# A change to a kernel

A Trainium2 kernel in raw Bass. Each change is traced through the code before it is run; then its result is given, and at the end why.

## The kernel

This version passes the check below. Lines that stand in the diff are not repeated here, as marked.

~~~python
from contextlib import ExitStack
import concourse.bass as bass
from concourse import mybir
P = 128
ALU = mybir.AluOpType
ACT = mybir.ActivationFunctionType
F32 = mybir.dt.float32
I32 = mybir.dt.int32
# ... lines 9 to 15 stand in the diff
    N = F + 1
    H1, H2 = w1.shape[1], w2.shape[1]
    M1, M2 = H1 // P, H2 // P
    L2 = M1 * M2
# ... lines 20 to 43 stand in the diff
    KT = 8
# ... lines 45 to 53 stand in the diff
            return ctx.enter_context(nc.sbuf_tensor(name, shape, dt))
        def ps(name, shape):
            return ctx.enter_context(nc.psum_tensor(name, shape, F32))
        def sem(name):
            return ctx.enter_context(nc.semaphore(name))
# ... lines 59 to 65 stand in the diff
        x_lo = sb("x_lo", [P, JG + 1, R], F32R)
        w_hi = sb("w_hi", [P, JG + 1, H1], F32R)
        w_lo = sb("w_lo", [P, JG + 1, H1], F32R)
        w2_sb = sb("w2_sb", [P, M1, H2])
        w3_sb = sb("w3_sb", [P, M2])
        b1_sb = sb("b1_sb", [P, M1])
        b2_sb = sb("b2_sb", [P, M2])
        h1_sb = sb("h1_sb", [P, M1, R])
        h2_sb = sb("h2_sb", [P, M2, R])
        y_sb = sb("y_sb", [P, B // P])
        y_rows = sb("y_rows", [B // P, P])
        ids_all = h1_sb[:, 0:2, :].rearrange("p m r -> p (m r)")[:, 0:B // P * F].bitcast(I32).rearrange(
            "p (t f) -> p t f", f=F)
# ... lines 79 to 102 stand in the diff
        h2_ps = ps("h2_ps", [P, M2, R])
        ids_ps = ps("ids_ps", [P, 512])
        fetch_ps = ps("fetch_ps", [P, 512])
        ones_set = sem("ones_set")
        ident_made = sem("ident_made")
        picks_zero = sem("picks_zero")
        picks_made = sem("picks_made")
# ... lines 110 to 120 stand in the diff
        dense_w_in = sem("dense_w_in")
        mlp_w_in = sem("mlp_w_in")
        dense_w_sum = sem("dense_w_sum")
        x_hi_made = sem("x_hi_made")
        x_lo_made = sem("x_lo_made")
        idx_in = [sem(f"idx_in{v}") for v in range(4)]
        dense_in = [sem(f"dense_in{u}") for u in range(2)]
        gathered = [[sem(f"gathered{u}_{k}") for k in range(NG)] for u in range(2)]
        tiles_begun = sem("tiles_begun")
        transposed = sem("transposed")
        vecs_by_act = sem("vecs_by_act")
        vecs_by_dve = sem("vecs_by_dve")
        ids_spread = sem("ids_spread")
        compared = sem("compared")
        onehot_used = sem("onehot_used")
        fetched = sem("fetched")
# ... lines 137 to 142 stand in the diff
        relu2_done = sem("relu2_done")
        y_done = sem("y_done")
        y_kept = sem("y_kept")
        y_turned = sem("y_turned")
        y_ready = sem("y_ready")
# ... lines 148 to 155 stand in the diff
                step((i, 1), (i, 0))
                step((i + 1, 0), (i, 1))
            last_step(PASSES - 1)
        def columns(i, r):
            if isinstance(i, int) and i == PASSES - 1 and r > 0:
                return slice((r - 1) * P, r * P)
            return slice(0, R)
        def h1_half(half, spare):
            return fetch_ps[:].rearrange("p (m r) -> p m r", r=R) if spare and half else h1_ps
        block = ctx.enter_context(nc.Block())
        @block.sync
        def _(sp):
            def load_idx(i, v):
                sp.dma_start(idx[v][:], ids[bass.ds(i * (4 * P) + v * P, P), :]).then_inc(idx_in[v], 16)
            def load_dense(i, v):
                u = v % 2
                sp.dma_start(rows[u][:, 0, :], dense[bass.ds(i * (4 * P) + v * P, P), :]).then_inc(dense_in[u], 16)
            load_idx(0, 0)
            sp.dma_start(ids_all, ids.rearrange("(t p) f -> p t f", p=P)).then_inc(ids_in, 16)
            for v in range(1, 4):
                load_idx(0, v)
            for v in range(2):
# ... lines 178 to 198 stand in the diff
                load_dense(*((i, v + 2) if v < 2 else (i + 1, v - 2)))
                if more:
                    load_idx(i + 1, v)
            with sp.Fori(0, PASSES - 1) as i:
                for v in range(4):
                    refill(i, v, True)
            for v in range(2):
                refill(PASSES - 1, v, False)
            sp.wait_ge(y_ready, 1)
            sp.dma_start(out.rearrange("(t p) o -> t (p o)", p=P), y_rows[:]).then_inc(out_written, 16)
            sp.wait_ge(out_written, 16)
        @block.gpsimd
# ... lines 211 to 223 stand in the diff
            pool.affine_select(out=ident[:], in_=ones[:], compare_op=ALU.is_equal, fill=0.0, base=0,
                               pattern=[[-1, P]], channel_multiplier=1).then_inc(ident_made, 1)
            pool.wait_ge(picks_zero, 1)
            pool.affine_select(out=pick_f, in_=pick_f, compare_op=ALU.not_equal, fill=1.0, base=0,
                               pattern=[[-1, X], [0, P]], channel_multiplier=1).then_inc(picks_made, 1)
            with pool.Fori(0, PASSES) as i:
                for v in range(4):
                    pool.wait_ge(idx_in[v], i * 16 + 16)
                    pool.wait_ge(transposed, i * (4 * NG) + groups_of(v - 1))
                    pool.sem_inc(tiles_begun, 1)
                    gather_tile(v)
        @block.tensor
        def _(pe):
            def transpose_rows(i, v, ks=range(NG), after=lambda k: None):
                u = v % 2
                for k in ks:
                    group = groups[k]
                    kk = v * NG + k
                    n_gathers = len([f for f in group if f])
                    pe.wait_ge(gathered[u][k], i * (32 * n_gathers) + (v // 2 + 1) * 16 * n_gathers)
                    if k == 0:
# ... lines 245 to 252 stand in the diff
            def dots(i, v):
                end = (v + 1) * NG
                vs = vecs[v // 2][:, v % 2]
                pe.wait_ge(vecs_by_act, i * (2 * NG) + (end + 1) // 2 + 1)
                pe.wait_ge(vecs_by_dve, i * (2 * NG) + end // 2 + 1)
                if v % 2 == 0:
                    pe.wait_ge(fetched, i * (2 * X) + (v // 2 + 1) * X)
                if not (isinstance(i, int) and i == 0 and v == 0):
                    pe.wait_ge(inter_by_act, i * (4 * NA) + v * NA)
# ... lines 262 to 292 stand in the diff
                tiles = i * 4 + (r + 1) * 2 if cols == slice(0, R) else i * 4 + r + 2
                bank = h1_half(half, spare)
                for n in some:
                    m, at = divmod(n, 3 * (JG + 1))
# ... lines 297 to 302 stand in the diff
                        pe.wait_ge(fetched, ROUNDS * X)
                    elif n == 0:
                        pe.wait_ge(relu1_done, i * (2 * M1) + r * M1 + M1 // 2)
                    if n == 2 * (JG + 1) and half == 0:
                        pe.wait_ge(x_lo_made, tiles)
                    if at < 2 * (JG + 1):
                        jj, w, x = at // 2, (w_hi, w_lo)[at % 2], x_hi
                    else:
                        jj, w, x = at - 2 * (JG + 1), w_hi, x_lo
                    last = pe.matmul(bank[:, m, cols], w[:, jj, c0:c0 + P], x[:, jj, cols],
                                     start=(at == 0), stop=(at == 3 * (JG + 1) - 1))
                    if n == L1 - 1:
                        last.then_inc(h1_done, 1)
            def layer2(i, r, some):
                cols = columns(i, r)
                for n in some:
                    m, k = n // M1, n % M1
                    if n == 0:
                        pe.wait_ge(relu1_done, i * (2 * M1) + (r + 1) * M1)
                    last = pe.matmul(h2_ps[:, m, cols], w2_sb[:, k, m * P:(m + 1) * P],
                                     h1_sb[:, k, cols], start=(k == 0), stop=(k == M1 - 1))
                    if n == L2 - 1:
                        last.then_inc(h2_done, 1)
            def layer3(i, r):
                pe.wait_ge(relu2_done, i * (2 * M2) + (r + 1) * M2)
                cols = columns(i, r)
                for t in range(cols.start // P, cols.stop // P):
                    for k in range(M2):
                        last = pe.matmul(h1_ps[:, 0, t:t + 1], h2_sb[:, k, t * P:(t + 1) * P], w3_sb[:, k:k + 1],
                                         start=(k == 0), stop=(k == M2 - 1))
                last.then_inc(y_done, 1)
            pe.sem_inc(transposed, groups_of(0))
            pe.wait_ge(ident_made, 1)
            pe.wait_ge(ids_cast, X)
            for n, bank in enumerate((vec_ps[0], vec_ps[1], ids_ps, fetch_ps)):
                for t in range(4):
                    last = pe.transpose(bank[0:X, t * P:(t + 1) * P], ids_f[:, 4 * n + t, :], ident[:])
                last.then_inc(ids_turned, 1)
            pe.wait_ge(ids_ready, 4)
            pe.wait_ge(picks_cast, 1)
            def fetch_first(items_):
# ... lines 344 to 350 stand in the diff
                i, r = now
                v = r * 2
                if prev:
                    spread_ids(i * 2 + r + 1, 0)
# ... lines 355 to 437 stand in the diff
                        copy_vecs(act, nc.scalar.copy, i, v, k, vecs_by_act)
# ... lines 439 to 448 stand in the diff
                act.wait_ge(inter_by_dve, i * (4 * ND) + (v + 1) * ND)
                nc.scalar.copy(x_hi[:, :, (v % 2) * P:(v % 2 + 1) * P], inter[:]).then_inc(x_hi_made, 1)
# ... lines 451 to 456 stand in the diff
                        k = what * (M1 // 2) + m
                        nc.scalar.activation(h1_sb[:, k, cols], bank[:, m, cols], ACT.Relu,
                                             bias=b1_sb[:, k:k + 1]).then_inc(relu1_done, 1)
                else:
                    act.wait_ge(h2_done, i * 2 + r + 1)
                    for m in range(M2):
                        nc.scalar.activation(h2_sb[:, m, cols], h2_ps[:, m, cols], ACT.Relu,
                                             bias=b2_sb[:, m:m + 1]).then_inc(relu2_done, 1)
# ... lines 465 to 497 stand in the diff
                take_products(i, 2)
                rectify(i, 0, 1)
                split_input(i, 2)
# ... lines 501 to 529 stand in the diff
            for k, f in enumerate(SPREAD):
                dve.tensor_copy(ids_f[:, :, k], ids_all[:, :, f - 1]).then_inc(ids_cast, 1)
            dve.wait_ge(rows_counted, 1)
            dve.tensor_copy(row_of[:], row_of_i[:]).then_inc(rows_cast, 1)
            dve.wait_ge(picks_made, 1)
            dve.tensor_copy(pick[:], pick_f).then_inc(picks_cast, 1)
# ... lines 536 to 543 stand in the diff
                dve.tensor_tensor(piece(n, False), staged_piece(n), piece(n, True).bitcast(F32),
                                  ALU.subtract).then_inc(lo_made, 1)
# ... lines 546 to 571 stand in the diff
                dve.tensor_tensor(x_lo[:, :, mine], inter[:], x_hi[:, :, mine].bitcast(F32),
                                  ALU.subtract).then_inc(x_lo_made, 1)
            def keep_y(i, r):
                dve.wait_ge(y_done, i * 2 + r + 1)
                cols = columns(i, r)
                a, n = cols.start // P, (cols.stop - cols.start) // P
                at = i * 4 + r * 2 if n > 1 else i * 4 + 2 + a
                dve.tensor_copy(y_sb[:, bass.ds(at, n)], h1_ps[:, 0, a:a + n]).then_inc(y_kept, 1)
            def step(now, prev):
                i, r = now
# ... lines 582 to 619 stand in the diff
            dve.wait_ge(y_turned, 1)
# ... lines 621 to 636 stand in the diff
    import concourse.bacc as bacc
    from concourse.bass_utils import run_bass_kernel_spmd
    nc = bacc.Bacc("TRN2", target_bir_lowering=False, num_devices=1)
    given = {name: np.ascontiguousarray(inputs[name]) for name in INPUTS}
    given["W_top1_laid"] = lay_out_w1(given["W_top1"])
    arrays, aps = {}, {}
    for name, a in given.items():
        arrays[f"in_{name}"] = a
        aps[name] = nc.dram_tensor(f"in_{name}", a.shape, mybir.dt.from_np(a.dtype), kind="ExternalInput").ap()
    batch = aps["r_dense_features"].shape[0]
    out = nc.dram_tensor("out", (batch, 1), F32, kind="ExternalOutput").ap()
    dlrm_tower(nc, aps["r_dense_features"], aps["ids"], [aps[t] for t in TABLES], aps["W_top1"],
               aps["W_top1_laid"], aps["b_top1"], aps["W_top2"], aps["b_top2"], aps["W_top3"], out)
    r = run_bass_kernel_spmd(nc, [arrays], core_ids=[0])
    return r.results[0]["out"]
~~~

## The check

Each version is built for the chip and then run in the instruction-level simulator with its race detector on. The run must end, and the outputs must be finite and agree with the reference within bounds. A version can fail by a data race, a semaphore race, a deadlock, NaN or inf, wrong values, a read of memory that it has not written, or a refusal by the build. The simulator fills memory that was never written with NaN and refuses most reads of bytes that still belong to an earlier tile. The race detector takes semaphore waits and drains, with what follows from them, as order. Queue order serves between TensorE's matmuls and transposes, except in the row-tile case below; on another engine it does not order a compute instruction's write after an earlier compute instruction's read, whatever the distance. It also counts as data races, when nothing orders them, two engines on one PSUM bank and 32-partition quadrant, reads included; two matmuls from different row tiles of one tiling mode into one bank and quadrant; and two Pool instructions in which different Q7 cores both read or both write the same 16 partitions, the cores being counted from each operand's start partition. A wait on an engine's compute instruction covers its earlier compute instructions. Most reads of SBUF or PSUM bytes last written under another tensor's name are refused, padding included.

## Change 1, to the kernel above

~~~diff
--- before.py
+++ after.py
@@ -9,7 +9,9 @@
 F16 = mybir.dt.float16
 U32 = mybir.dt.uint32
 F32R = mybir.dt.float32r
-SPREAD = (5, 6, 9, 24, 26)
+VECTORS = 27
+SPREAD = (5, 6, 9, 14, 18, 24, 26)
+ORDER = [f for f in range(VECTORS) if f not in SPREAD] + list(SPREAD)
 def dlrm_tower(nc, dense, ids, tables, w1, w1_laid, b1, w2, b2, w3, out):
     B, D = dense.shape
     F = len(tables)
@@ -20,24 +22,19 @@
     PAIRS = N * (N - 1) // 2
     R = 2 * P
     ROUNDS = B // R
-    assert D == P and B % (2 * R) == 0 and w1.shape[0] == 2 * D + PAIRS
+    assert D == P and B % (2 * R) == 0 and w1.shape[0] == 2 * D + PAIRS and N == VECTORS
     PASSES = ROUNDS // 2
     Q = 4
     QS = P // Q
-    J = N - 1
-    JG = -(-J // Q)
-    jcount = [min(JG, J - g * JG) for g in range(Q)]
+    COLS = 15
+    JG = -(-COLS // Q)
+    count = [min(JG, COLS - g * JG) for g in range(Q)]
+    SECOND = 14
+    merged = [(max(1, g * JG), min(12, g * JG + JG - 1) - max(1, g * JG) + 1) for g in range(Q)]
     HALF = QS // 2
-    ACT_Q = 3
-    NA, ND = ACT_Q * Q + 1, (Q - ACT_Q) * Q
-    rest = [f for f in range(N) if f not in SPREAD]
-    groups = []
-    for f in rest:
-        g = groups[-1] if groups else None
-        if g and len(g) < 4 and (len(g) == 1 or f - g[-1] == g[1] - g[0]):
-            g.append(f)
-        else:
-            groups.append([f])
+    NA, ND = Q * Q + 1, Q * Q
+    NR = N - len(SPREAD)
+    groups = [list(range(a, min(a + 4, NR))) for a in range(0, NR, 4)]
     NG = len(groups)
     X = len(SPREAD)
     V = tables[SPREAD[0] - 1].shape[0]
@@ -45,9 +42,10 @@
     KP = V // KT
     assert V == KP * KT and KP <= P and all(tables[f - 1].shape[0] == V for f in SPREAD)
     KH = KT // 2
-    EARLY = 3
-    ITEM_AFTER = 4
-    assert X == 5
+    EARLY = 5
+    IN_TILE, BEFORE_DOTS, AFTER_LAYER1, AFTER_LAYER2, AFTER_LAYER3, LAST = [0], [1], [2, 3], [4], [5], [6]
+    ITEM_AFTER = 2
+    assert X == 7
     L1 = M1 // 2 * 3 * (JG + 1)
     with ExitStack() as ctx:
         def sb(name, shape, dt=F32):
@@ -59,7 +57,7 @@
         ident = sb("ident", [P, P])
         ones = sb("ones", [P, P])
         idx = [sb(f"idx{v}", [P, F], I32) for v in range(4)]
-        rows = [sb(f"rows{u}", [P, len(rest), D]) for u in range(2)]
+        rows = [sb(f"rows{u}", [P, NR, D]) for u in range(2)]
         vecs = [sb(f"vecs{s}", [P, 2, P, N]) for s in range(2)]
         inter = sb("inter", [P, JG + 1, P])
         x_hi = sb("x_hi", [P, JG + 1, R], F32R)
@@ -79,24 +77,37 @@
         w_dense2 = sb("w_dense2", [P, H1])
         ids_f = w_dense2[:, 0:B // P * X].rearrange("p (t k) -> p t k", k=X)
         ids_t = sb("ids_t", [X, B], F16)
-        pick_f = inter[0:X, 0:X, :]
+        pick_f = vecs[0][:].rearrange("p t b n -> p (t b n)")[0:X, 0:X * P].rearrange(
+            "p (k q) -> p k q", q=P)
         pick = sb("pick", [X, X, P], F16)
         row_of_i = sb("row_of_i", [P, KT], I32)
         row_of = sb("row_of", [P, KT])
-        stage = [sb(f"stage{s}", [P, KT * D]) for s in range(2)]
-        WP = KT * D // H1
-        N_PIECES = X + (JG + 1) // WP
-        assert KT * D % H1 == 0 and (JG + 1) % WP == 0
         t_hi = sb("t_hi", [P, X, KT, D], F32R)
         t_lo = sb("t_lo", [P, X, KT, D], F32R)
+        mask_i = sb("mask_i", [P, JG], I32)
+        mask_f = sb("mask_f", [P, JG])
+        mask = sb("mask", [P, JG], I32)
+        SIZE = KT * D
+        WP = SIZE // H1
+        W_PIECES = -(-(JG + 1) // WP)
+        N_PIECES = X + W_PIECES
+        IN_VECS = min(X, 2 * P * N // SIZE)
+        assert SIZE % H1 == 0 and X <= IN_VECS + 1 and W_PIECES == 3 and (JG + 1) % WP == 1
+        def places(n):
+            return slice((n - X) * WP, min((n - X + 1) * WP, JG + 1))
         def piece(n, hi):
             if n < X:
                 return (t_hi if hi else t_lo)[0:KP, n].rearrange("p t d -> p (t d)")
-            a = (n - X) * WP
-            return (w_hi if hi else w_lo)[:, a:a + WP, :].rearrange("p j n -> p (j n)")
+            return (w_hi if hi else w_lo)[:, places(n), :].rearrange("p j n -> p (j n)")
         def staged_piece(n):
-            return stage[n % 2][0:KP] if n < X else stage[n % 2][:]
-        onehot = [sb(f"onehot{h}", [P, KH, R], F32R) for h in range(2)]
+            if n < IN_VECS:
+                return vecs[1][:].rearrange("p t b n -> p (t b n)")[0:KP, n * SIZE:(n + 1) * SIZE]
+            if n < X:
+                return w2_sb[:].rearrange("p m n -> p (m n)")[0:KP]
+            if n < N_PIECES - 1:
+                return h1_sb[:].rearrange("p m r -> p (m r)")
+            return h2_sb[:].rearrange("p m r -> p (m r)")
+        onehot = [[sb(f"onehot{b}_{h}", [P, KH, R], F32R) for h in range(2)] for b in range(2)]
         vec_ps = [ps(f"vec_ps{k}", [P, 512]) for k in range(2)]
         dots_ps = ps("dots_ps", [P, 2, 512])
         h1_ps = ps("h1_ps", [P, M1 // 2, R])
@@ -110,11 +121,13 @@
         picks_cast = sem("picks_cast")
         rows_counted = sem("rows_counted")
         rows_cast = sem("rows_cast")
+        mask_begun = sem("mask_begun")
+        mask_steps = sem("mask_steps")
         ids_in = sem("ids_in")
         ids_cast = sem("ids_cast")
         ids_turned = sem("ids_turned")
         ids_ready = sem("ids_ready")
-        staged = [sem(f"staged{s}") for s in range(2)]
+        staged = [sem(f"staged{n}") for n in range(N_PIECES)]
         hi_made = sem("hi_made")
         lo_made = sem("lo_made")
         pads_zero = sem("pads_zero")
@@ -137,6 +150,7 @@
         dots_done = sem("dots_done")
         inter_by_act = sem("inter_by_act")
         inter_by_dve = sem("inter_by_dve")
+        quadrants_begun = sem("quadrants_begun")
         h1_done = sem("h1_done")
         relu1_done = sem("relu1_done")
         h2_done = sem("h2_done")
@@ -148,8 +162,8 @@
         out_written = sem("out_written")
         def groups_of(tiles):
             return (tiles + 2) * NG
-        def number(i, r, k):
-            return i * (2 * X) + (r + 1) * X + k
+        def item(i, r, k):
+            return i * (2 * X) + (r + 1) * X + k, ((r + 1) * X + k) % 2
         def passes(eng, step, last_step):
             step((0, 0), None)
             with eng.Fori(0, PASSES - 1) as i:
@@ -178,21 +192,25 @@
                 load_dense(0, v)
             for n in range(N_PIECES):
                 if n == X:
+                    sp.wait_ge(ids_cast, X)
                     sp.wait_ge(ids_turned, 4)
                     sp.dma_start(w_dense2[:], w1[D + PAIRS:2 * D + PAIRS, :]).then_inc(dense_w_in, 16)
-                if n >= 2:
-                    sp.wait_ge(hi_made, n - 1)
-                    sp.wait_ge(lo_made, n - 1)
+                if n == X + 1:
+                    sp.wait_ge(hi_made, n)
+                    sp.wait_ge(lo_made, n)
                 if n < X:
                     src = tables[SPREAD[n] - 1].rearrange("(p t) d -> p (t d)", t=KT)
                 else:
-                    src = w1_laid[:, (n - X) * WP * H1:(n - X + 1) * WP * H1]
-                sp.dma_start(staged_piece(n), src).then_inc(staged[n % 2], 16)
-                if n == 1:
+                    src = w1_laid[:, places(n).start * H1:places(n).stop * H1]
+                sp.dma_start(staged_piece(n), src).then_inc(staged[n], 16)
+                if n == X - 1:
                     with nc.allow_non_contiguous_dma(reason="a few hundred numbers, once"):
                         sp.dma_start(b1_sb[:], b1.rearrange("(m p) -> p m", p=P)).then_inc(mlp_w_in, 16)
                         sp.dma_start(b2_sb[:], b2.rearrange("(m p) -> p m", p=P)).then_inc(mlp_w_in, 16)
                         sp.dma_start(w3_sb[:], w3.rearrange("(m p) o -> p (m o)", p=P)).then_inc(mlp_w_in, 16)
+                if n == X:
+                    sp.wait_ge(hi_made, X)
+                    sp.wait_ge(lo_made, X)
                     sp.dma_start(w2_sb[:], w2.rearrange("(m p) n -> p m n", p=P)).then_inc(mlp_w_in, 16)
             def refill(i, v, more):
                 sp.wait_ge(transposed, i * (4 * NG) + groups_of(v + 1))
@@ -211,13 +229,15 @@
         def _(pool):
             def gather_tile(v):
                 for k, group in enumerate(groups):
-                    for f in group:
+                    for s in group:
+                        f = ORDER[s]
                         if f:
                             nc.gpsimd.indirect_dma_start(
-                                out=rows[v % 2][:, rest.index(f), :], out_offset=None, in_=tables[f - 1][:, :],
+                                out=rows[v % 2][:, s, :], out_offset=None, in_=tables[f - 1][:, :],
                                 in_offset=bass.IndirectOffsetOnAxis(ap=idx[v][:, f - 1:f].bitcast(U32), axis=0),
                             ).then_inc(gathered[v % 2][k], 16)
             pool.iota(row_of_i[:], pattern=[[1, KT]], base=0, channel_multiplier=KT).then_inc(rows_counted, 1)
+            pool.iota(mask_i[:], pattern=[[-1, JG]], base=0, channel_multiplier=1).then_inc(mask_begun, 1)
             pool.memset(ones[:], 1.0).then_inc(ones_set, 1)
             pool.memset(pick_f, 0.0).then_inc(picks_zero, 1)
             pool.wait_ge(ones_set, 1)
@@ -245,8 +265,8 @@
                         pe.wait_ge(dense_in[u], i * 32 + (v // 2 + 1) * 16)
                     freed = vecs_by_dve if kk % 2 else vecs_by_act
                     pe.wait_ge(freed, i * (2 * NG) + kk // 2 + 1)
-                    for s, f in enumerate(group):
-                        last = pe.transpose(vec_ps[kk % 2][:, s * P:(s + 1) * P], rows[u][:, rest.index(f), :],
+                    for n, s in enumerate(group):
+                        last = pe.transpose(vec_ps[kk % 2][:, n * P:(n + 1) * P], rows[u][:, s, :],
                                             ident[:])
                     last.then_inc(transposed, 1)
                     after(k)
@@ -262,31 +282,33 @@
                     pe.wait_ge(inter_by_dve, i * (4 * ND) + v * ND)
                 for b in range(P):
                     q, n = b // QS, b % QS
-                    o = (n % HALF) * J
-                    last = pe.matmul(dots_ps[q * 32:q * 32 + N, n // HALF, o:o + J], vs[:, b, :],
-                                     vs[:, b, 1:N], start=True, stop=True)
+                    o = (n % HALF) * N
+                    last = pe.matmul(dots_ps[q * 32:q * 32 + N, n // HALF, o:o + N], vs[:, b, :],
+                                     vs[:, b, :], start=True, stop=True)
                     if n == QS - 1:
                         last.then_inc(dots_done, 1)
             def spread_ids(round_, k):
                 pe.matmul(ids_ps[:, 0:R], pick[:, k, :], ids_t[:, bass.ds(round_ * R, R)],
                           start=True, stop=True).then_inc(ids_spread, 1)
-            def fetch(k, m, for_round, halves=(0, 1)):
+            def fetch(k, m, buf, for_round, halves=(0, 1)):
                 for h in halves:
-                    if h == 0:
+                    pe.wait_ge(compared, m * 2 + h + 1)
+                    if h == 0 and not (isinstance(m, int) and m == 0):
+                        pe.wait_ge(fetched, m)
+                    spreads = h == 0 and k < X - 1
+                    if spreads:
                         pe.wait_ge(compared, m * 2 + 2)
-                        if not (isinstance(m, int) and m == 0):
-                            pe.wait_ge(fetched, m)
                     for t in range(KH):
                         for part in (t_hi, t_lo):
-                            last = pe.matmul(fetch_ps[:, 0:R], part[0:KP, k, h * KH + t, :], onehot[h][0:KP, t, :],
+                            last = pe.matmul(fetch_ps[:, 0:R], part[0:KP, k, h * KH + t, :], onehot[buf][h][0:KP, t, :],
                                              start=(h == 0 and t == 0 and part is t_hi),
                                              stop=(h == 1 and t == KH - 1 and part is t_lo))
+                            if spreads and t == 0 and part is t_hi:
+                                spread_ids(for_round, k + 1)
                     last.then_inc(onehot_used, 1)
-                    if h == 0 and k < X - 1:
-                        spread_ids(for_round, k + 1)
             def fetch_items(i, r, ks, halves=(0, 1)):
                 for k in ks:
-                    fetch(k, number(i, r, k), i * 2 + r + 1, halves)
+                    fetch(k, *item(i, r, k), i * 2 + r + 1, halves)
             def layer1(i, r, half, some=range(L1)):
                 cols = columns(i, r)
                 spare = isinstance(i, int) and i == PASSES - 1
@@ -297,6 +319,7 @@
                     c0 = (half * (M1 // 2) + m) * P
                     if n == 0 and half == 0:
                         pe.wait_ge(lo_made, N_PIECES)
+                        pe.wait_ge(mlp_w_in, 64)
                         pe.wait_ge(x_hi_made, tiles)
                         pe.wait_ge(y_kept, i * 2 + r + 1)
                     elif n == 0 and spare:
@@ -344,7 +367,7 @@
                 for k in items_:
                     pe.wait_ge(hi_made, k + 1)
                     pe.wait_ge(lo_made, k + 1)
-                    fetch(k, k, 0)
+                    fetch(k, k, k % 2, 0)
             def shares(k, n):
                 return range((k - 1) * n // (NG - 1), k * n // (NG - 1)) if k else range(0)
             def step(now, prev):
@@ -355,83 +378,82 @@
                     def with_layer1(k):
                         layer1(*prev, 0, shares(k, L1))
                         if k == ITEM_AFTER:
-                            fetch_items(i, r, [0])
+                            fetch_items(i, r, IN_TILE)
                     transpose_rows(i, v, after=with_layer1)
-                    fetch_items(i, r, [1])
+                    fetch_items(i, r, BEFORE_DOTS)
                     dots(i, v)
                     layer1(*prev, 1)
-                    fetch_items(i, r, [2])
+                    fetch_items(i, r, AFTER_LAYER1)
                     transpose_rows(i, v + 1, after=lambda k: layer2(*prev, shares(k, L2)))
-                    fetch_items(i, r, [3])
+                    fetch_items(i, r, AFTER_LAYER2)
                     layer3(*prev)
+                    fetch_items(i, r, AFTER_LAYER3)
                 else:
                     spread_ids(0, 0)
                     fetch_first(range(EARLY))
                     transpose_rows(i, v)
                     fetch_first(range(EARLY, X))
                     spread_ids(1, 0)
-                    fetch_items(i, r, [0, 1])
                     dots(i, v)
+                    fetch_items(i, r, IN_TILE + BEFORE_DOTS + AFTER_LAYER1)
                     transpose_rows(i, v + 1)
-                    fetch_items(i, r, [2, 3])
+                    fetch_items(i, r, AFTER_LAYER2 + AFTER_LAYER3)
                 dots(i, v + 1)
-                fetch_items(i, r, [4])
+                fetch_items(i, r, LAST)
             def last_step(i):
                 transpose_rows(i, 2, after=lambda k: layer1(i, 0, 0, shares(k, L1)))
                 dots(i, 2)
+                transpose_rows(i, 3, [0])
                 layer1(i, 0, 1)
-                transpose_rows(i, 3, range(2))
+                transpose_rows(i, 3, [1])
                 layer2(i, 0, range(L2))
                 layer3(i, 0)
                 layer1(i, 1, 0)
-                transpose_rows(i, 3, range(2, 4))
+                transpose_rows(i, 3, [2])
                 layer1(i, 1, 1)
-                transpose_rows(i, 3, range(4, NG), after=lambda k: layer2(
-                    i, 1, range((k - 4) * L2 // (NG - 4), (k - 3) * L2 // (NG - 4))))
+                transpose_rows(i, 3, range(3, NG - 1))
+                layer2(i, 1, range(L2))
                 layer3(i, 1)
+                transpose_rows(i, 3, [NG - 1])
                 dots(i, 3)
                 layer1(i, 2, 0)
                 layer1(i, 2, 1)
                 layer2(i, 2, range(L2))
                 layer3(i, 2)
-            pe.wait_ge(mlp_w_in, 64)
             passes(pe, step, last_step)
             pe.wait_ge(y_kept, ROUNDS + 2)
             pe.transpose(h2_ps[0:B // P, 0, 0:P], y_sb[:], ident[:]).then_inc(y_turned, 1)
         def copy_vecs(eng, copy, i, v, k, done):
             kk = v * NG + k
-            group = groups[k]
-            n = len(group)
-            step = group[1] - group[0] if n > 1 else 1
+            a, n = groups[k][0], len(groups[k])
             eng.wait_ge(transposed, i * (4 * NG) + groups_of(0) + kk + 1)
-            copy(vecs[v // 2][:, v % 2, :, group[0]:group[-1] + 1:step].rearrange("p b f -> p f b"),
+            copy(vecs[v // 2][:, v % 2, :, a:a + n].rearrange("p b f -> p f b"),
                  vec_ps[kk % 2][:, 0:n * P].rearrange("p (f b) -> p f b", f=n)).then_inc(done, 1)
-        def copy_inter(copy, q, g, done):
-            n = jcount[g]
-            src = dots_ps[q * 32:q * 32 + N, :, 0:HALF * J].rearrange(
-                "p h (s j) -> p j h s", j=J)[:, g * JG:g * JG + n]
-            dst = inter[g * 32:g * 32 + N, 0:n, q * QS:(q + 1) * QS].rearrange("p j (h s) -> p j h s", h=2)
-            copy(dst, src).then_inc(done, 1)
+        def products_of(q, a, n):
+            return dots_ps[q * 32:q * 32 + N, :, 0:HALF * N].rearrange(
+                "p h (s j) -> p j h s", j=N)[:, a:a + n]
+        def inter_of(q, g, a, n):
+            return inter[g * 32:g * 32 + N, a:a + n, q * QS:(q + 1) * QS].rearrange("p j (h s) -> p j h s", h=2)
         @block.scalar
         def _(act):
             def copy_fetched(slot, k, m):
                 act.wait_ge(onehot_used, m * 2 + 2)
-                nc.scalar.copy(vecs[slot][:, :, :, SPREAD[k]],
+                nc.scalar.copy(vecs[slot][:, :, :, NR + k],
                                fetch_ps[:, 0:R].rearrange("p (t b) -> p t b", t=2)).then_inc(fetched, 1)
             def copy_items(i, r, ks):
                 for k in ks:
-                    copy_fetched((r + 1) % 2, k, number(i, r, k))
+                    copy_fetched((r + 1) % 2, k, item(i, r, k)[0])
             act.sem_inc(vecs_by_act, 1)
             def split(n):
-                act.wait_ge(staged[n % 2], 16 * (n // 2 + 1))
+                act.wait_ge(staged[n], 16)
                 if n == N_PIECES - 1:
                     act.wait_ge(dense_w_sum, 1)
                 nc.scalar.copy(piece(n, True), staged_piece(n)).then_inc(hi_made, 1)
-            for n in range(X + 2):
-                if n < X:
-                    split(n)
-                if 2 <= n < EARLY + 2:
+            for n in range(X):
+                split(n)
+                if n >= 2:
                     copy_fetched(0, n - 2, n - 2)
+            assert X - 2 == EARLY
             def take_vectors(i, v, ks=range(NG)):
                 for k in ks:
                     if (v * NG + k) % 2 == 0:
@@ -439,10 +461,11 @@
             def take_products(i, v):
                 if not (isinstance(i, int) and i == 0 and v == 0):
                     act.wait_ge(x_lo_made, i * 4 + v)
-                for q in range(ACT_Q):
+                for q in range(Q):
                     act.wait_ge(dots_done, i * (4 * Q) + v * Q + q + 1)
                     for g in range(Q):
-                        copy_inter(nc.scalar.copy, q, g, inter_by_act)
+                        nc.scalar.copy(inter_of(q, g, 0, count[g]),
+                                       products_of(q, g * JG, count[g])).then_inc(inter_by_act, 1)
                 nc.scalar.copy(inter[:, JG, :], vecs[v // 2][:, v % 2, :, 0]).then_inc(inter_by_act, 1)
             def split_input(i, v):
                 act.wait_ge(inter_by_act, i * (4 * NA) + (v + 1) * NA)
@@ -451,6 +474,7 @@
             def rectify(i, r, what):
                 cols = columns(i, r)
                 if what < 2:
+                    act.wait_ge(mlp_w_in, 64)
                     act.wait_ge(h1_done, i * 4 + r * 2 + what + 1)
                     bank = h1_half(what, isinstance(i, int) and i == PASSES - 1)
                     for m in range(M1 // 2):
@@ -465,33 +489,36 @@
             def step(now, prev):
                 i, r = now
                 v = r * 2
-                take_vectors(i, v)
                 if prev:
-                    copy_items(i, r, [0])
+                    take_vectors(i, v, range(ITEM_AFTER + 2))
+                    copy_items(i, r, IN_TILE)
+                    take_vectors(i, v, range(ITEM_AFTER + 2, NG))
                     rectify(*prev, 0)
-                    copy_items(i, r, [1])
+                    copy_items(i, r, BEFORE_DOTS)
                 else:
+                    take_vectors(i, v)
                     for k in range(EARLY, X):
                         copy_fetched(0, k, k)
-                    copy_items(i, r, [0, 1])
+                    split(X)
+                    act.wait_ge(lo_made, X)
                 take_products(i, v)
                 if prev:
                     rectify(*prev, 1)
                 split_input(i, v)
                 if prev:
-                    copy_items(i, r, [2])
+                    copy_items(i, r, AFTER_LAYER1)
                 else:
-                    for n in range(X, N_PIECES):
-                        split(n)
+                    copy_items(i, r, IN_TILE + BEFORE_DOTS + AFTER_LAYER1)
                 take_vectors(i, v + 1)
                 if prev:
                     rectify(*prev, 2)
-                    copy_items(i, r, [3])
                 else:
-                    copy_items(i, r, [2, 3])
+                    for n in range(X + 1, N_PIECES):
+                        split(n)
+                copy_items(i, r, AFTER_LAYER2 + AFTER_LAYER3)
                 take_products(i, v + 1)
                 split_input(i, v + 1)
-                copy_items(i, r, [4])
+                copy_items(i, r, LAST)
             def last_step(i):
                 take_vectors(i, 2)
                 rectify(i, 0, 0)
@@ -501,29 +528,31 @@
                 take_vectors(i, 3, range(2))
                 rectify(i, 0, 2)
                 rectify(i, 1, 0)
-                take_vectors(i, 3, range(2, 4))
                 rectify(i, 1, 1)
-                take_vectors(i, 3, range(4, NG))
+                take_vectors(i, 3, range(2, NG))
                 rectify(i, 1, 2)
                 take_products(i, 3)
                 split_input(i, 3)
                 for what in range(3):
                     rectify(i, 2, what)
-            act.wait_ge(mlp_w_in, 64)
             act.wait_ge(pads_zero, 1)
             passes(act, step, last_step)
         @block.vector
         def _(dve):
-            def compare(m, halves=(0, 1)):
+            def compare(m, buf, halves=(0, 1)):
                 for h in halves:
                     if h == 0:
                         dve.wait_ge(ids_spread, m + 1)
-                    if not (isinstance(m, int) and m == 0):
-                        dve.wait_ge(onehot_used, m * 2 - 1 + h)
+                    if not (isinstance(m, int) and m < 2):
+                        dve.wait_ge(onehot_used, m * 2 - 3 + h)
                     dve.tensor_tensor(
-                        onehot[h][0:KP], ids_ps[0:KP, 0:R].rearrange("p (o r) -> p o r", o=1).to_broadcast([KP, KH, R]),
+                        onehot[buf][h][0:KP],
+                        ids_ps[0:KP, 0:R].rearrange("p (o r) -> p o r", o=1).to_broadcast([KP, KH, R]),
                         row_of[0:KP, h * KH:(h + 1) * KH].rearrange("p (t o) -> p t o", o=1).to_broadcast([KP, KH, R]),
                         ALU.is_equal).then_inc(compared, 1)
+            def compare_items(i, r, ks):
+                for k in ks:
+                    compare(*item(i, r, k))
             dve.sem_inc(vecs_by_dve, 1)
             dve.sem_inc(y_kept, 1)
             dve.wait_ge(ids_in, 16)
@@ -536,8 +565,19 @@
             for n, bank in enumerate((vec_ps[0], vec_ps[1], ids_ps, fetch_ps)):
                 dve.wait_ge(ids_turned, n + 1)
                 dve.tensor_copy(ids_t[:, n * 512:(n + 1) * 512], bank[0:X, :]).then_inc(ids_ready, 1)
+            dve.wait_ge(mask_begun, 1)
+            dve.tensor_copy(mask_f[:], mask_i[:]).then_inc(mask_steps, 1)
+            dve.wait_ge(mask_steps, 1)
+            for g in range(Q):
+                mine = slice(g * 32, (g + 1) * 32)
+                dve.tensor_scalar(mask_f[mine], mask_f[mine], -float(g * (32 + JG) + SECOND // 2), None,
+                                  ALU.add).then_inc(mask_steps, 1)
+            dve.wait_ge(mask_steps, Q + 1)
+            dve.tensor_tensor(mask_f[:], mask_f[:], mask_f[:], ALU.mult).then_inc(mask_steps, 1)
+            dve.wait_ge(mask_steps, Q + 2)
+            dve.tensor_scalar(mask[:], mask_f[:], 40.0, None, ALU.is_gt).then_inc(mask_steps, 1)
+            dve.wait_ge(mask_steps, Q + 3)
             dve.wait_ge(rows_cast, 1)
-            dve.wait_ge(picks_cast, 1)
             dve.memset(inter[:], 0.0).then_inc(pads_zero, 1)
             def split(n):
                 dve.wait_ge(hi_made, n + 1)
@@ -546,26 +586,30 @@
             for k in range(X):
                 split(k)
                 if k < EARLY:
-                    compare(k)
-            def split_weights():
-                for n in range(X, N_PIECES):
+                    compare(k, k % 2)
+            def split_weights(pieces):
+                for n in pieces:
                     if n == N_PIECES - 1:
                         dve.wait_ge(dense_w_in, 16)
-                        dve.wait_ge(staged[n % 2], 16 * (n // 2 + 1))
-                        dense_part = stage[n % 2][:, (WP - 1) * H1:WP * H1]
+                        dve.wait_ge(staged[n], 16)
+                        dense_part = staged_piece(n)
                         dve.tensor_tensor(dense_part, dense_part, w_dense2[:], ALU.add).then_inc(dense_w_sum, 1)
                     split(n)
             def take_vectors(i, v, ks=range(NG)):
                 for k in ks:
                     if (v * NG + k) % 2 == 1:
                         copy_vecs(dve, dve.tensor_copy, i, v, k, vecs_by_dve)
-            def take_products(i, v):
-                if not (isinstance(i, int) and i == 0 and v == 0):
-                    dve.wait_ge(x_lo_made, i * 4 + v)
-                for q in range(ACT_Q, Q):
-                    dve.wait_ge(dots_done, i * (4 * Q) + v * Q + q + 1)
-                    for g in range(Q):
-                        copy_inter(dve.tensor_copy, q, g, inter_by_dve)
+            def merge_products(i, v):
+                for q in range(Q):
+                    dve.wait_ge(inter_by_act, i * (4 * NA) + v * NA + (q + 1) * Q)
+                    dve.sem_inc(quadrants_begun, 1)
+                    for g, (c, n) in enumerate(merged):
+                        a = c - g * JG
+                        dve.copy_predicated(
+                            inter_of(q, g, a, n),
+                            mask[g * 32:g * 32 + N, a:a + n].rearrange("p (j h s) -> p j h s", h=1, s=1).to_broadcast(
+                                [N, n, 2, HALF]),
+                            products_of(q, c + SECOND, n)).then_inc(inter_by_dve, 1)
             def split_input(i, v):
                 dve.wait_ge(x_hi_made, i * 4 + v + 1)
                 mine = slice((v % 2) * P, (v % 2 + 1) * P)
@@ -582,38 +626,41 @@
                 v = r * 2
                 if prev:
                     take_vectors(i, v, range(0, 2))
-                    compare(number(i, r, 0), [0])
+                    compare(*item(i, r, 0), [0])
                     take_vectors(i, v, range(2, 4))
-                    compare(number(i, r, 0), [1])
+                    compare(*item(i, r, 0), [1])
                     take_vectors(i, v, range(4, NG))
-                    compare(number(i, r, 1))
-                    compare(number(i, r, 2))
+                    compare_items(i, r, [1, 2])
+                    merge_products(i, v)
+                    compare_items(i, r, [3, 4])
+                    take_vectors(i, v + 1)
+                    split_input(i, v)
+                    compare_items(i, r, [5])
+                    keep_y(*prev)
+                    compare_items(i, r, [6])
                 else:
                     take_vectors(i, v)
-                    for m in range(EARLY, X + 3):
-                        compare(m)
-                take_products(i, v)
-                if not prev:
+                    for m in range(EARLY, X + 1):
+                        compare(m, m % 2)
+                    split_weights([X])
+                    merge_products(i, v)
                     split_input(i, v)
-                    split_weights()
-                take_vectors(i, v + 1)
-                compare(number(i, r, 3))
-                if prev:
-                    split_input(i, v)
-                compare(number(i, r, 4))
-                if prev:
-                    keep_y(*prev)
-                take_products(i, v + 1)
+                    compare_items(i, r, [1, 2, 3, 4])
+                    take_vectors(i, v + 1)
+                    split_weights(range(X + 1, N_PIECES))
+                    compare_items(i, r, [5, 6])
+                merge_products(i, v + 1)
                 split_input(i, v + 1)
             def last_step(i):
                 take_vectors(i, 2)
-                take_products(i, 2)
+                merge_products(i, 2)
                 take_vectors(i, 3, range(2))
                 split_input(i, 2)
                 keep_y(i, 0)
-                take_vectors(i, 3, range(2, NG))
+                take_vectors(i, 3, range(2, NG - 1))
                 keep_y(i, 1)
-                take_products(i, 3)
+                take_vectors(i, 3, [NG - 1])
+                merge_products(i, 3)
                 split_input(i, 3)
                 keep_y(i, 2)
             passes(dve, step, last_step)
@@ -621,16 +668,25 @@
             dve.tensor_copy(y_rows[:], h2_ps[0:B // P, 0, 0:P]).then_inc(y_ready, 1)
 TABLES = [f"tbl_{f}" for f in range(26)]
 INPUTS = ["r_dense_features", "ids", *TABLES, "W_top1", "b_top1", "W_top2", "b_top2", "W_top3"]
+def columns_of_pairs():
+    pairs = {}
+    for c in range(15):
+        for i in range(VECTORS):
+            if 0 < (i - c) % VECTORS <= 13:
+                pairs[i, c] = c
+            elif 1 <= c <= 12 and i != c + 14:
+                pairs[i, c] = c + 14
+    assert len({frozenset(p) for p in ((i, j) for (i, _), j in pairs.items())}) == len(pairs) == 351
+    return pairs
 def lay_out_w1(w1):
     import numpy as np
-    n, d, quadrants = 27, 128, 4
-    places = -(-(n - 1) // quadrants)
-    laid = np.zeros((128, places + 1, w1.shape[1]), w1.dtype)
-    for i in range(n - 1):
-        for j in range(i + 1, n):
-            g, jj = divmod(j - 1, places)
-            laid[32 * g + i, jj] = w1[d + i * n - i * (i + 1) // 2 + j - i - 1]
-    laid[:, places] = w1[:d]
+    n, d, quadrants = VECTORS, 128, 4
+    laid = np.zeros((128, 5, w1.shape[1]), w1.dtype)
+    for (i, c), j in columns_of_pairs().items():
+        g, jj = divmod(c, 4)
+        a, b = sorted((ORDER[i], ORDER[j]))
+        laid[32 * g + i, jj] = w1[d + a * n - a * (a + 1) // 2 + b - a - 1]
+    laid[:, 4] = w1[:d]
     return laid.reshape(128, -1)
 def kernel(**inputs):
     import numpy as np
~~~

### Trace

1. The diff, hunk by hunk.
- Constants: SPREAD grows from 5 to 7 entries, ORDER lists the other 20 slots first, N is asserted 27.
- JG becomes 4, NA becomes 17, ND becomes 16. Groups become five runs of up to four slots, so NG = 5.
- EARLY = 5, ITEM_AFTER goes from 4 to 2, X = 7, and item lists get names.
- `rows` takes NR slots. `pick_f` moves from `inter` into `vecs[0]`. `stage` goes; staging uses `vecs[1]`, `w2_sb`, `h1_sb`, `h2_sb`. `mask_i`, `mask_f`, `mask` and a second `onehot` buffer are new.
- Semaphores: `mask_begun`, `mask_steps`, one `staged` per piece, `quadrants_begun`.
- SP: new waits around pieces X and X+1, with `w2` loaded after piece 6 is split.
- Pool: gathers go by slot, plus a mask iota.
- PE: full 27-column dots, `fetch` with a buffer index and the spread moved inside, `layer1` waiting on `mlp_w_in`, a new step order.
- ACT: copies every quadrant. DVE: builds the mask, then merges by `copy_predicated`.
- Host: a new weight layout.

2. Are the pair layout and mask consistent? The iota gives p − jj. With p = 32g+n and jj = c−4g, subtracting `g * (32 + JG) + SECOND // 2` leaves n − c − 7. The square exceeds 40 when n − c ≥ 14 or n − c ≤ 0. `columns_of_pairs` wants column c+14 for exactly those rows when 1 ≤ c ≤ 12. `merged` is (1,3), (4,4), (8,4), (12,1), so c runs over 1..12. Row 0 at c=14 gives (−14) mod 27 = 13 and stays unmerged. The pair count is 15·13 + 12·13 = 351. The values agree.

3. Are the mask operands ordered and legal? Each DVE stage waits on `mask_steps` 1, Q+1, Q+2, Q+3. `copy_predicated` has one tensor input in PSUM and its mask in SBUF at the start partition of its output. 16·27 = 432 columns fit a bank. DVE reads quadrant q only after `inter_by_act` reaches v·17 + 4(q+1), when ACT has left that quadrant, so the Trainium skill's PSUM page rule on two engines in one bank and quadrant is kept.

4. Is reused staging safe? Shapes imply H1 = 512 (WP = 2, W_PIECES = 3). IN_VECS = 6912//1024 = 6, so piece 6 lies in `w2_sb`, pieces 7 and 8 in `h1_sb`, piece 9 in `h2_sb`.
- `ids_all` shares `h1_sb`; `sp.wait_ge(ids_cast, X)` precedes piece 7.
- Piece 8 waits `hi_made` and `lo_made` at 8.
- `w2` waits both at 7.
- ACT's writes into `vecs[1]` follow `act.wait_ge(lo_made, X)`.
- `pick_f` in `vecs[0]` is read by DVE before `picks_cast`, and PE waits on that before any transpose or fetch whose result ACT or DVE stores there.

These are closed by the named waits. No `pe`, `act` or `dve` line shown waits on `quadrants_begun`; it is only incremented.

5. Does the first step (0,0) run through? Items 0 to 4: ACT splits piece n, then copies item n−2; DVE splits k and compares k; PE's fetch m needs `fetched` m and `compared` 2m+2. Piece 2 is split before item 0 is copied, and no cycle forms.
- DVE then compares 5, 6, 7. Item 7's spread is PE's eighth, from `spread_ids(1, 0)`.
- DVE compares 8 to 11; PE fetches items 7 to 10, each spreading the next.
- After `take_vectors(i, v + 1)`, pieces 8 and 9 are split. ACT's split of 9 waits `dense_w_sum`, which DVE gives after split 8.
- DVE compares 12 and 13; PE fetches 11 and 12, runs dots, fetches 13.

At the end `compared` = 28, `ids_spread` = 14 and `fetched` = 14 will be reached.

6. Step (0,1), with prev = (0,0): v = 2 and item(0,1,0) is m = 14, buffer 0. PE issues `spread_ids(2, 0)`, the fifteenth, then `transpose_rows(i, v, after=with_layer1)`. Each k transposes, increments `transposed`, then calls `after(k)`. Layer 1's waits are `lo_made` 10, `mlp_w_in` 64, `x_hi_made` 2 and `x_lo_made` 2, all met by the first step.

At k = 2, `if k == ITEM_AFTER:` calls `fetch_items(i, r, IN_TILE)`, so all of item 14 is fetched before k = 3 is transposed. In `fetch`, h = 0 waits `compared` 29, then `fetched` 14. As k = 0 < X−1, `spreads` holds and `pe.wait_ge(compared, m * 2 + 2)` asks for 30.

7. Can DVE supply 30? Its program in this step is:
- `take_vectors(i, v, range(0, 2))`
- `compare(*item(i, r, 0), [0])`
- `take_vectors(i, v, range(2, 4))`
- `compare(*item(i, r, 0), [1])`

With NG = 5 and v = 2, kk = 10 + k, so DVE owns odd k: 1 and 3. For k = 1, `transposed` has arrived, and the first half's compare brings `compared` to 29 (`ids_spread` 15 and `onehot_used` 25 are met). Next is k = 3, kk = 13, with `eng.wait_ge(transposed, i * (4 * NG) + groups_of(0) + kk + 1)`, that is 10 + 14 = 24.

PE has given the initial 10, plus 10 for tiles 0 and 1, plus k = 0, 1, 2 of tile 2: 23. The 24th comes from k = 3, which stands behind the fetch on PE.

8. Does any line break this? PE waits for `compared` ≥ 30, incremented only by DVE's `compare`. DVE waits for `transposed` ≥ 24, incremented only by PE's transposes after the initial `sem_inc`. Could the second half be avoided? No: without the spread wait, h = 1 still asks for m·2+2 before k = 3. ACT's `take_vectors(i, v, range(ITEM_AFTER + 2))` takes k = 0 and 2 and then waits on `onehot_used` 30, so it offers no help. Before the change ITEM_AFTER was 4, behind the transpose of k = 3, so DVE's copy of k = 3 was available first.

9. Space: the tensors total roughly 203,000 bytes per partition against about 208 KiB (212,992), so about 9 KiB is left. Parity of the double-buffered onehot: 2X = 14 is even, so item m uses buffer m % 2, and the wait at 2m−3+h covers item m−2.

10. Forecast. Steps 2 to 5 and 9 show no earlier race, refusal or unwritten read. Steps 6 to 8 give a circular wait between PE (`compared` 30) and DVE (`transposed` 24) in the second round, on every schedule. The remaining engines stop behind it, so the run should never end.

Verdict before the run: it deadlocks (chance of passing: 3 in 100).

### Result

The version deadlocked.

~~~text
DeadlockException: Deadlock detected!
simulate(): machine quiescent with 41 timeline(s) still parked — deadlock:
  core 0 I-1182: parked on SemWait { wait: SyncWait { sync_type: semaphore, id: 152, ant_name: Some("compared"), wait_mode: sem_ge_reg, wait_value: None, wait_reg: Some("PE_tmp_1179") }, receive_overhead_ns: 29 }
  core 0 I-1201: parke
~~~

## Trying a fix

Steps 6 to 8 found this: the message's `PE_tmp_1179` wait on `compared` is PE's in `fetch`, its count hidden in a register; the text is cut at I-1201. DVE must supply both halves' compares before copying k = 3, which keeps `ITEM_AFTER = 2`.

~~~diff
--- before.py
+++ after.py
@@ -628,6 +628,6 @@
                     take_vectors(i, v, range(0, 2))
                     compare(*item(i, r, 0), [0])
+                    compare(*item(i, r, 0), [1])
                     take_vectors(i, v, range(2, 4))
-                    compare(*item(i, r, 0), [1])
                     take_vectors(i, v, range(4, NG))
                     compare_items(i, r, [1, 2])
~~~

The second compare now needs only `ids_spread` 15 and `onehot_used` 26, both given before PE's fetch. `compared` reaches 30, then PE transposes k = 3; its bank was freed by DVE's copy of k = 1, and k = 4 needs only ACT's copy of k = 2. Counts and space stay unchanged. The remaining items and the last step trace through without a cycle, but a race could have been hidden. Chance of passing: 85 in 100.

The patched version passed the check.

The pass confirms that the cycle is gone and that no second fault shows in the check; the patched version was not run on a chip. The swap cures the fault and adds no wait. It gives up the second comparison's place behind DVE's copy of k = 3. `ITEM_AFTER = 3` is another place to mend, untested. "k = 4 needs only ACT's copy of k = 2" is false: PE also waits on `gathered[u][k]`.

## Why change 1 failed

In-order instruction streams decide the case: what one engine waits for must not stand, on the other engine, behind a wait for something the first gives later. The rule comes from the code, where each wait blocks what follows it on its engine. `ITEM_AFTER = 4` protected these lines before, since it put the fetch behind the transpose of k = 3. A chip would hang likewise, since the cycle is in the program's own semaphores.

The trace in hindsight. Steps 6 to 8 decided it, and their counts recount correctly. Step 6's list of layer 1's waits leaves out `y_kept` at 1, which `dve.sem_inc(y_kept, 1)` meets, so the cycle is not touched.

Step 4's sentence on `pick_f` holds as limited: PE's id transposes into `bank[0:X, ...]` precede `pe.wait_ge(picks_cast, 1)`, but their results go to `ids_t`, and the transposes and fetches whose results are stored in `vecs[0]` follow it.

Step 2 is false in "exactly those rows": the mask also takes row n = c + 14, which `columns_of_pairs` leaves out by `i != c + 14`. That row holds a vector's product with itself and its weights in `lay_out_w1` stay zero, so the layout still agrees.

Step 9's "roughly 203,000 bytes" is not itemised, and some shapes are left out; that the simulation started shows only that the build accepted the allocation. H1 = 512 in step 4 was inferred from the asserts.

The patched version's pass covers the mask, merge and staging in the simulator only.

To carry over. When work is moved earlier on one engine, check that what it waits for does not stand, on another engine or through a chain of engines, behind a wait for something that the first engine now gives only after that work. Here the work was a fetch, what it waited for was a comparison, and the wait in front of that was for a transpose that now follows the fetch.
